# A change to a kernel

A Trainium2 kernel in raw Bass. Each change is traced through the code before it is run; then its result is given, and at the end why.

## The inputs

From the reference program:

~~~python
kernel_name = 'mk_gnn_resnorm_d2_gnn_r8_48f0ff'
~~~

The reference program's inputs, by name, type and shape:

~~~text
x: float32 [6250, 128]
src: int32 [206250]
dst: int32 [206250]
edge_attr_64: float32 [206250, 64]
L0_gnn_W_pre: float32 [320, 128]
L0_gnn_b_pre: float32 [128]
L0_gnn_W_post1: float32 [1664, 128]
L0_gnn_b_post1: float32 [128]
L0_gnn_W_post2: float32 [128, 128]
L0_gnn_b_post2: float32 [128]
L1_gnn_gcn_w: float32 [128, 128]
L1_gnn_gcn_b: float32 [128]
L1_gnn_gat_w: float32 [128, 256]
L1_gnn_att_src: float32 [2, 128]
L1_gnn_att_dst: float32 [2, 128]
L1_gnn_gat_b: float32 [128]
L1_gnn_ln_gamma: float32 [128]
L1_gnn_ln_beta: float32 [128]
~~~

## The kernel

This version passes the check below. Parts that the changes do not touch are left out, as marked.

~~~python
from contextlib import ExitStack
import concourse.bass as bass
from concourse import mybir
F32 = mybir.dt.float32
BF16 = mybir.dt.bfloat16
F16 = mybir.dt.float16
I32 = mybir.dt.int32
ALU = mybir.AluOpType
ACT = mybir.ActivationFunctionType
ds = bass.ds
N = 6250
E = 206250
NP = 6400
NB = NP // 128
CH = 512
NPR = (E + 2 * CH - 1) // (2 * CH)
NCH = 2 * NPR
EP = NCH * CH
COLS = EP // 128
W = 32
# ... lines 21 to 28 left out
WD = 6
DW = 30
DB = WD * DW
# ... lines 32 to 39 left out
KW = 64 + W
GROUPS = [(g * 512, min(512, NP - g * 512)) for g in range((NP + 511) // 512)]
class Entry:
    def __init__(self, i, o):
        self.i, self.o = i, o
    def at(self, n=0):
        return self.i + (self.o + n)
    def slot(self, m):
        return self.o % m
    def uses(self, m, n=0):
        return (self.i + (self.o + m * (1 + n))) // m
    def first(self, m):
        return isinstance(self.i, int) and self.i + self.o < m
def pipeline(eng, T, U, D, stages):
    for i in range(D):
        for lag, f in stages:
            if i >= lag:
                f(Entry(i // U * U, i % U - lag))
    with eng.bass.Fori(D, T, U, engines=bass.OrderedEngineSet([eng.engine])) as i:
        for k in range(U):
            for lag, f in stages:
                f(Entry(i, k - lag))
    for k in range(D):
        for lag, f in stages:
            if k < lag:
                f(Entry(T, k - lag))
class Chain:
    def __init__(self, eng, sem):
        self.eng, self.sem, self.n = eng, sem, 0
# ... lines 69 to 76 left out
def build(nc, d, out, upto=99):
    with ExitStack() as top:
        def sem(name):
            return top.enter_context(nc.semaphore(name))
        def sbt(stack, name, shape, dt=F32):
            return stack.enter_context(nc.sbuf_tensor(name, shape, dt))
# ... lines 83 to 89 left out
        MD = dram("MD", [NCH, 128, 12], I32)
        DF = dram("DF", [EP])
        TBI = dram("TBI", [2 * TP], I32)
        TBF = dram("TBF", [TP], F32)
        X1D = dram("X1D", [NP, 128])
        XS = dram("XS", [NP, 128])
        RPD = dram("RPD", [NP])
        VL = dram("VL", [EP + 384, 2])
        WTD = dram("WTD", [2, NR * 128])
        TAB = dram("TAB", [NP, 130])
        ADT = dram("ADT", [NP, 2])
# ... lines 101 to 104 left out
        tb = sbt(top, "tb", [128, 4 * CH], I32)
        ident = sbt(top, "ident", [128, 128])
# ... lines 107 to 112 left out
        s_sync = sem("s_sync")
        s_pad = sem("s_pad")
        l_gw = sem("l_gw")
        with ExitStack() as ph:
# ... lines 117 to 120 left out
            dn = sbt(ph, "dn", [128, COLS], I32)
            dp = sbt(ph, "dp", [128, COLS], I32)
# ... lines 123 to 127 left out
            mc = sbt(ph, "mc", [128, 3, 128, 12], I32)
            hl = sbt(ph, "hl", [128, 2, CH], I32)
            vo = sbt(ph, "vo", [128, 3, CH, 2])
            vp = sbt(ph, "vp", [128, 6])
            rows = vo[0:1, :, :, :].rearrange("a g c k -> a (g c k)")[:, 0:7 * (NCH + 1)].rearrange("a (r n) -> a r n", r=7)
            rowi = hl[0:1, :, 0:NCH + 1]
            pf = vo[:, 2, 0:NCH, 0]
            tmp = sbt(ph, "tmp", [128, 2, NPR])
            cols = sbt(ph, "cols", [128, 7])
            odd = sbt(ph, "odd", [128, 1], I32)
            tabf = sbt(ph, "tabf", [128, 2, TJ])
            tabi = sbt(ph, "tabi", [128, 2, TJ], I32)
# ... lines 140 to 180 left out
            def _(e):
                e.memset(ident[:, :], 0.0).then_inc(p_c, 1)
                e.wait_ge(p_c, 1)
                e.affine_select(out=ident[:, :], in_=ident[:, :], compare_op=ALU.not_equal, fill=1.0,
# ... lines 185 to 207 left out
                e.dma_start(tb[0:1, 0:2 * TMAX].rearrange("a (k n) -> a k n", k=2), TBI.rearrange("(a k n) -> a k n", a=1, k=2)[:, :, 0:TMAX]).then_inc(p_fin, 16)
# ... lines 209 to 211 left out
            def _(e):
                e.wait_ge(p_in, 48)
                e.wait_ge(p_c, 3)
                for b in range(NB):
# ... lines 216 to 223 left out
                    if b == 0:
                        e.wait_ge(p_rw, 1)
                        for k in range(2):
                            n = (NPR, NCH)[k]
# ... lines 228 to 230 left out
            def _(e):
                for k in range(2):
                    e.dma_start(rowi[0:1, k, 0:NCH],
                                d["lin"][1:1 + EP].rearrange("(a c b) -> a c b", a=1, b=CH)[:, :, k * (CH - 1)],
                                allow_slow_non_contiguous=True).then_inc(p_row, 16)
                def chunks(g):
                    n = min(128, NCH - g * 128)
                    e.dma_start(mc[0:n, g % 3, :, :], d["meta"][g * 128:g * 128 + n, :, :]).then_inc(p_mc[g], 16)
                chunks(0)
                e.dma_start(dn[:, :], d["lin"][1:1 + EP].rearrange("(p t) -> p t", p=128)).then_inc(p_idx, 16)
                e.dma_start(dp[:, :], d["lin"][0:EP].rearrange("(p t) -> p t", p=128)).then_inc(p_idx, 16)
                for g in range(1, 3):
                    chunks(g)
                e.wait_ge(p_c, 3)
                for k in range(8):
                    e.mul(acc[:, 3 + k // 4, k % 4 * 1600:(k % 4 + 1) * 1600], ones[:, 0:1].to_broadcast([128, 1600]), 0.0).then_inc(p_z, 1)
                for b in range(NB):
                    g = b // 5
                    e.wait_ge(p_mm, b + 1)
                    if b % 5 == 0 and g >= 2:
                        e.wait_ge(p_out[g % 2], 32 * (g // 2))
                    e.copy(stg[:, g % 2, b % 5, :], pw[b % 4][:, 0:256]).then_inc(p_ev, 1)
                for g in range(4):
                    n = min(128, NCH - g * 128)
                    e.wait_ge(p_v, g + 1)
                    e.dma_start(VL[g * 128 * CH:(g * 128 + n) * CH, :].rearrange("(c x) k -> c x k", c=n),
                                vo[0:n, g % 3, :, :]).then_inc(p_vo, 16)
                    e.dma_start(MD[g * 128:g * 128 + n, :, :], mc[0:n, g % 3, :, :]).then_inc(p_md, 16)
                    if g == 0:
                        e.wait_ge(p_md, 16)
                        chunks(3)
                e.wait_ge(p_c, 11)
                e.dma_start(VL[EP:EP + 384, :].rearrange("(p k) x -> p (k x)", k=3), vp[:, :]).then_inc(p_vp, 16)
                e.wait_ge(p_vp, 16)
                e.wait_ge(p_vo, 64)
                e.wait_ge(p_md, 64)
            @blk.vector
            def _(e):
                ch = Chain(e, p_d)
                R = lambda k: rows[0:1, k, 0:NCH]
                e.wait_ge(p_row, 32)
                ch(e.tensor_copy(R(1), rowi[0:1, 0, 0:NCH]))
                ch(e.tensor_copy(R(2), rowi[0:1, 1, 0:NCH]))
                ch(e.memset(R(6), 1.0))
                ch.sync()
                ch(e.tensor_tensor(rowi[0:1, 0, 0:NCH], R(2), R(1), ALU.subtract))
                ch.sync()
                ch(e.tensor_scalar(rowi[0:1, 1, 0:NCH], rowi[0:1, 0, 0:NCH], 5, None, ALU.arith_shift_right))
                ch.sync()
                Q = lambda k: rows[0:1, k, 0:NPR]
                ch(e.tensor_tensor(Q(3), rowi[0:1, 1, 0:NCH:2], rowi[0:1, 1, 1:NCH:2], ALU.max))
                ch.sync()
                ch(e.tensor_scalar(Q(4), Q(3), 2.0, 2.0, ALU.mult, ALU.add))
                ch.sync()
                ch(e.tensor_tensor_scan(Q(5), Q(6), Q(4), 0.0, ALU.mult, ALU.add))
# ... lines 286 to 292 stand in the diff
                    ch(e.tensor_scalar(o, o, m, m, ALU.arith_shift_right, ALU.arith_shift_left))
                    ch.sync()
                    ch(e.tensor_scalar(tb[0:1, TK + k:TK + k + 1], o, float(-TLESS), None, ALU.add))
                ch.sync()
                e.engine_nop().then_inc(p_rw, 1)
                e.wait_ge(p_bc, 2)
                e.wait_ge(p_c, 9)
                ch(e.tensor_scalar(cols[:, 4:5], cols[:, 5:6], float(WB0), float(-WB0), ALU.is_ge, ALU.mult))
                ch.sync()
                ch(e.tensor_tensor(nid[:, :], cols[:, 5:6], cols[:, 4:5], ALU.add))
                ch(e.tensor_copy(ob[:, 0, 0:NPR], pb[0][:, 0:NPR]))
                ch(e.tensor_copy(pf[:, :], pb[1][:, 0:NCH]))
                ch(e.tensor_scalar(odd[:, :], odd[:, :], 1, None, ALU.bitwise_and))
                ch.sync()
                ch(e.tensor_copy(cols[:, 6:7], odd[:, :]))
                ch(e.tensor_tensor(tmp[:, 0, 0:NPR], pf[:, 1:NCH:2], pf[:, 0:NCH:2], ALU.subtract))
                ch.sync()
                ch(e.tensor_scalar(tmp[:, 0, 0:NPR], tmp[:, 0, 0:NPR], float(-W // 2), None, ALU.add))
                ch.sync()
                ch(e.scalar_tensor_tensor(ob[:, 1, 0:NPR], tmp[:, 0, 0:NPR], cols[:, 6:7], pf[:, 0:NCH:2],
                                          ALU.mult, ALU.add))
                ch.sync()
                for j in range(TJ):
                    t = tcol[:, j:j + 1]
                    ch(e.tensor_scalar(tmp[:, 0, 0:NPR], ob[:, 0, 0:NPR], t, None, ALU.is_le))
                    ch.sync()
                    ch(e.tensor_reduce(cols[:, 0:1], tmp[:, 0, 0:NPR], mybir.AxisListType.X, ALU.add))
                    ch.sync()
                    ch(e.tensor_scalar(tabf[:, 0, j:j + 1], cols[:, 0:1], -1.0, None, ALU.add))
                    ch.sync()
                    ch(e.tensor_scalar(tmp[:, 0, 0:NPR], iotaC[:, 0:NPR], tabf[:, 0, j:j + 1], None, ALU.is_equal))
                    ch.sync()
                    for k in range(2):
                        ch(e.tensor_tensor(tmp[:, 1, 0:NPR], tmp[:, 0, 0:NPR], ob[:, k, 0:NPR], ALU.mult))
                        ch.sync()
                        ch(e.tensor_reduce(cols[:, 1 + k:2 + k], tmp[:, 1, 0:NPR], mybir.AxisListType.X, ALU.add))
                        ch.sync()
                    ch(e.tensor_tensor(cols[:, 3:4], t, cols[:, 1:2], ALU.subtract))
                    ch.sync()
                    ch(e.tensor_scalar(cols[:, 4:5], cols[:, 3:4], float(W // 2), cols[:, 2:3], ALU.mult, ALU.add))
                    ch(e.tensor_scalar(tabf[:, 0, j:j + 1], tabf[:, 0, j:j + 1], 2.0, cols[:, 6:7], ALU.mult, ALU.add))
                    ch.sync()
                    ch(e.tensor_scalar(tabf[:, 1, j:j + 1], cols[:, 4:5], float(N), None, ALU.min))
                    ch.sync()
                ch.sync()
                e.tensor_copy(tabi[:, :, :], tabf[:, :, :]).then_inc(p_tab, 1)
# ... lines 339 to 346 left out
                for g in range(4):
                    n = min(128, NCH - g * 128)
# ... lines 349 to 376 left out
        if upto < 2:
            return
        phase_n1(nc, d, locals())
        if upto < 3:
            return
        with ExitStack() as mid:
            gw = sbt(mid, "gw", [128, 128])
            gwT = sbt(mid, "gwT", [128, 2, 128])
            at = sbt(mid, "at", [128, 2, 2])
            gb = sbt(mid, "gb", [128, 3, 128])
            phase_sum(nc, d, locals())
            phase_gcn(nc, d, locals())
        if upto < 5:
            return
        phase_gat(nc, d, locals())
        phase_n3(nc, d, locals(), out)
def wait(e, s, v):
    if not isinstance(v, int) or v > 0:
        e.wait_ge(s, v)
def keep(e, regs, j, b):
    e.reg_mov(regs[j.slot(len(regs))], b)
    return b
def kept(e, regs, j):
    return e.snap(regs[j.slot(len(regs))], min_val=0, max_val=N)
def wait_sync(e, s, v, pad):
    e.wait_ge(s, v)
    e.sem_inc(pad, 1)
def load_T(e, tb, k):
    return e.value_load(tb[0:1, TK + k:TK + k + 1], min_val=NCH - TLESS, max_val=TMAX - TLESS) + TLESS
def chunk_of(e, tb, j):
    return e.value_load(tb[0:1, ds(j.at(), 1)], min_val=0, max_val=NCH - 1)
def pair_of(e, tb, j):
    return e.value_load(tb[0:1, ds(j.at(), 1)], min_val=0, max_val=NCH - 2)
def wait_pair(e, s, j, n):
    if j.o % 2 == 0:
        e.wait_ge(s[j.slot(4) // 2], n * j.uses(4))
def base_of(e, tb, j):
    return e.value_load(tb[0:1, ds(j.at() + TMAX, 1)], min_val=0, max_val=N)
def phase_l0(nc, d, v):
    sbt, pst = v["sbt"], v["pst"]
    used = []
    def sem(name):
        used.append(nc.alloc_semaphore(name=name))
        return used[-1]
    acc, baseF, tb = v["acc"], v["baseF"], v["tb"]
# ... lines 422 to 435 stand in the diff
        BS = sbt(ph, "BS", [128, 2, 2, CH])
        SN = sbt(ph, "SN", [128, 2, 2, 128])
        I2 = sbt(ph, "I2", [128, 2, W])
        Z = pst(ph, "Z", [128, CH])
        ET = [pst(ph, f"ET{k}", [128, CH]) for k in range(2)]
        SS = pst(ph, "SS", [128, 512])
        SX = pst(ph, "SX", [128, 512])
        BK = [pst(ph, f"BK{k}", [128, CH]) for k in range(2)]
        TT = pst(ph, "TT", [128, 512])
# ... lines 445 to 456 stand in the diff
        s_d2 = sem("l_d2")
        s_r = sem("l_r")
        s_a1 = sem("l_a1")
        s_p2 = sem("l_p2")
        s_p2t = sem("l_p2t")
        s_e1 = sem("l_e1")
        s_t1 = sem("l_t1")
        s_d3 = sem("l_d3")
        s_p3 = [sem(f"l_p3{a}") for a in range(2)]
        s_a2 = [sem(f"l_a2{a}") for a in range(2)]
        s_sq = sem("l_sq")
        s_p4 = sem("l_p4")
        s_e2 = sem("l_e2")
        s_d4a = sem("l_d4a")
        s_d4b = sem("l_d4b")
        s_i = sem("l_i")
        s_pool = v["s_pool"]
# ... lines 474 to 499 stand in the diff
                for h in range(2):
                    e.dma_start(WB[64:KW, k + h, :], Btab[ds(bases[h], W), :]).then_inc(l_in[r], 16)
                if not j.first(4):
                    wait_sync(e, s_zr, done, s_sync)
                e.dma_start(dstb[64:KW, two, :].rearrange("p a n -> p (a n)"),
                            DF[ds(e0, 2 * CH)].partition_broadcast(W)).then_inc(l_db[r], 16)
            def load_dst(j):
# ... lines 507 to 525 stand in the diff
                                         bass.IndirectOffsetOnAxis(ap=ms[:, k, s:s + 1], axis=0)).then_inc(l_g[k], 16)
            pipeline(e, T, U, D, [(0, gather)])
        @blk.vector
        def _(e):
            e.memset(ST[:, :, :, :], 0.0).then_inc(s_i, 1)
            e.memset(SN[:, :, :, :], 0.0).then_inc(s_i, 1)
            halves = ident[:, :].rearrange("p (a h n) -> p a h n", a=2, h=2)
            e.tensor_tensor(I2[:, :, :], halves[:, :, 0, :], halves[:, :, 1, :], ALU.add).then_inc(s_i, 1)
            e.wait_ge(s_i, 3)
            T = load_T(e, tb, 0)
            def d1(j):
                k = j.slot(4)
                wait_pair(e, l_db, j, 16)
                e.tensor_scalar(ZR[64:KW, k, :], dstb[64:KW, k, :], baseF[64:KW, ds(j.at(), 1)], nid[64:KW, 0:1],
# ... lines 540 to 548 stand in the diff
                if not j.first(4):
                    wait(e, s_p4, j.at(-3))
                e.scalar_tensor_tensor(oh[:, k, :, :], iotaW[:, 0:W].unsqueeze(1).to_broadcast([128, 8, W]),
                                       baseF[:, ds(j.at(), 1)],
                                       md[:, k, :].unsqueeze(2).to_broadcast([128, 8, W]),
                                       ALU.add, ALU.is_equal).then_inc(s_oh, 1)
            def d3(j):
                k, q = j.slot(4), j.slot(2)
                wait(e, s_p2t, j.at(1))
                wait_pair(e, l_m, j, 16)
                if not j.first(1):
                    wait(e, s_d3, j.at())
                e.tensor_tensor_scan(ST[:, q, 0, :], mm2[:, k // 2, 0, ds(k % 2 * CH, CH)], ET[q][:, :], ST[:, 1 - q, 0, CH - 1:CH],
                                     ALU.mult, ALU.max)
                e.tensor_tensor_scan(ST[:, q, 1, :], mm2[:, k // 2, 1, ds(k % 2 * CH, CH)], ET[q][:, :], ST[:, 1 - q, 1, CH - 1:CH],
                                     ALU.max, ALU.min).then_inc(s_d3, 1)
            regs = [e.alloc_register(f"l_base{k}") for k in range(4)]
            def base(j):
                keep(e, regs, j, base_of(e, tb, j))
            def d4(j, S, n, lo, turn, s_out):
                b = kept(e, regs, j)
                wait(e, s_t1, turn)
                if not j.first(1):
                    wait(e, s_out, j.at())
                a = acc[:, lo:lo + n, ds(b, W)]
                e.tensor_tensor(a, a, S, ALU.add).then_inc(s_out, 1)
            def d4a(j):
                d4(j, S1v[j.slot(2)], 3, 0, j.at(1), s_d4a)
            def d4b(j):
                d4(j, S2v[j.slot(2)], 2, 3, j.at(3), s_d4b)
            pipeline(e, T, U, D, [(6, d4a), (8, d4b), (4, base), (2, d2), (0, d1), (3, hot), (4, d3)])
        @blk.scalar
# ... lines 581 to 589 stand in the diff
                k = j.slot(4)
                wait(e, s_oh, j.at(1))
                e.copy(ohb[:, k, :, :], oh[:, k, 0:4, :]).then_inc(s_a1, 1)
            def masks(j):
                if j.o % 2:
                    return
                c = pair_of(e, tb, j)
                r = j.slot(4) // 2
                if not j.first(4):
                    wait(e, s_d3, j.at(-2))
                    e.sem_inc(s_pad, 1)
                e.dma_start(mm2[:, r, :, :], MM[:, ds(c * CH, 2 * CH)].partition_broadcast(128)).then_inc(l_m[r], 16)
            def back(j, a):
                q = j.slot(2)
                wait(e, s_p3[a], j.at(1))
                e.copy(BS[:, q, a, :], BK[a][:, :]).then_inc(s_a2[a], 1)
            def a2a(j):
                back(j, 0)
            def a2b(j):
                back(j, 1)
            def e1(j):
                wait(e, s_p2, j.at(1))
                if j.first(1):
                    e.wait_ge(s_i, 3)
                if not j.first(2):
                    wait(e, s_t1, j.at(-1))
                q = j.slot(2)
                p = slice(2 * q * W, (2 * q + 2) * W)
                e.copy(SN[p, q, :, :], SS[p, 0:256].rearrange("p (a n) -> p a n", a=2)).then_inc(s_e1, 1)
            def e2(j):
                wait(e, s_p4, j.at(1))
                wait(e, s_t1, j.at(1))
                q = j.slot(2)
                p = slice(2 * (1 - q) * W, 2 * (2 - q) * W)
                e.copy(SN[p, q, :, :], SX[p, 0:256].rearrange("p (a n) -> p a n", a=2)).then_inc(s_e2, 1)
            pipeline(e, T, U, D, [(5, e1), (2, a1), (2, masks), (3, half), (5, a2a), (5, a2b), (6, e2)])
        @blk.tensor
        def _(e):
            e.wait_ge(l_we, 64)
            e.wait_ge(s_i, 3)
            T = load_T(e, tb, 0)
            def p1(j):
                q, k = j.slot(2), j.slot(4)
                wait(e, s_zr, j.at(1))
                wait_pair(e, l_in, j, 48)
                if not j.first(1):
                    wait(e, s_d2, j.at())
                for s in range(4):
                    mm = e.matmul(Z[:, s * 128:(s + 1) * 128], ZR[0:KW, k, s * 128:(s + 1) * 128], WB[0:KW, k, :],
                                  start=True, stop=True)
                mm.then_inc(s_p1, 1)
            def p2(j):
# ... lines 642 to 653 stand in the diff
                for a in range(2):
                    t = e.matmul(TT[:, (1 + a) * 2 * W:(2 + a) * 2 * W], SN[:, j.slot(2), a, :],
                                 I2[:, :, :].rearrange("p a n -> p (a n)"), start=True, stop=True)
                return t
            def turn(j):
                wait(e, s_e1, j.at(1))
                wait(e, s_e2, j.at(-1))
                if not j.first(1):
                    wait(e, s_d4a, j.at())
                wait(e, s_d4b, j.at(-2))
                return halves(j)
            def t1(j):
                turn(j)
                wait(e, s_a1, j.at(1))
                for s in range(4):
# ... lines 669 to 675 stand in the diff
                    halves(j).then_inc(s_t1, 1)
            def p3(j, a):
                q = j.slot(2)
                if a == 0:
                    wait(e, s_d3, j.at(1))
                for s in range(4):
                    mm = e.transpose(BK[a][:, s * 128:(s + 1) * 128], ST[:, q, a, s * 128:(s + 1) * 128], ident[:, :])
                mm.then_inc(s_p3[a], 1)
            def p3a(j):
                p3(j, 0)
            def p3b(j):
                p3(j, 1)
            def p4(j):
                q, k = j.slot(2), j.slot(4)
                wait(e, s_a2[1], j.at(1))
                for s in range(4):
                    r = 2 * (1 - q) + s % 2
                    mm = e.matmul(SX[r * W:(r + 1) * W, 0:256], oh[:, k, 4 + s, :], BS[:, q, :, s * 128:(s + 1) * 128],
                                  start=(s < 2), stop=(s >= 2))
                mm.then_inc(s_p4, 1)
            pipeline(e, T, U, D, [(6, p4), (5, p3a), (5, p3b), (1, p1), (5, t1), (7, t2), (3, p2)])
    recycle(nc, used)
def steps(n, stages, before=None):
    for i in range(n + max(lag for lag, _ in stages)):
        if before is not None and i < n:
            before(i)
        for lag, f in stages:
            if 0 <= i - lag < n:
                f(i - lag)
def recycle(nc, used):
    with nc.Block() as blk:
        @blk.gpsimd
        def _(e):
            for s in used:
                e.sem_clear(s)
    for s in used:
        nc.release_semaphore(s)
def phase_n1(nc, d, v):
    sbt, pst = v["sbt"], v["pst"]
    used = []
    def sem(name):
        used.append(nc.alloc_semaphore(name=name))
        return used[-1]
    acc, ident, ones, dinv = v["acc"], v["ident"], v["ones"], v["dinv"]
    iotaW, nid, RPD = v["iotaW"], v["nid"], v["RPD"]
    X1D, XS, DQ, DEG = v["X1D"], v["XS"], v["DQ"], v["DEG"]
    NG = len(GROUPS)
    with ExitStack() as ph:
# ... lines 724 to 747 left out
        TR = [pst(ph, f"TR{k}", [128, 512]) for k in range(2)]
        XT = pst(ph, "XT", [128, 512])
# ... lines 750 to 770 left out
        s_r = sem("n_r")
# ... lines 772 to 819 left out
        def _(e):
# ... lines 821 to 887 left out
            def ee(g):
# ... lines 889 to 891 left out
                if g >= 2:
                    e.wait_ge(s_r, g - 1)
                ch(e.tensor_tensor(rr[:, g % 2, 0:n], PY[:, 0:n], xb[:, g % 2, 0:n], ALU.add))
                ch.raises(s_e)
            def f1(g):
                _, n, nb = cols(g)
                q = g % 2
                e.wait_ge(s_r, g + 1)
# ... lines 900 to 925 left out
        def _(e):
# ... lines 927 to 937 left out
            def h(g):
# ... lines 939 to 941 left out
                e.activation(hh[:, q, 0:n], hh[:, q, 0:n], ACT.Relu, bias=b1[:, 0:1])
# ... lines 943 to 956 left out
        def _(e):
            e.wait_ge(s_dv, 1)
            e.transpose(DG[:, 0:NB], nm[:, 3, :], ident[0:NB, 0:NB]).then_inc(s_tq, 1)
# ... lines 960 to 968 left out
            def r(g):
# ... lines 970 to 974 left out
                for b in range(nb):
                    mm = e.transpose(TR[q][:, b * 128:(b + 1) * 128], rr[:, q, b * 128:(b + 1) * 128], ident[:, :])
                mm.then_inc(s_r, 1)
            def s(g):
# ... lines 979 to 982 left out
                for b in range(nb):
                    o = c.start + b * 128
                    mm = e.transpose(XT[:, b * 128:(b + 1) * 128], acc[:, 0, o:o + 128], ident[:, :])
                mm.then_inc(s_s, 1)
            def b(g):
# ... lines 988 to 996 left out
                for p, t in ((1, P1[q]), (2, PP[2]), (0, PP[0])):
# ... lines 998 to 1001 left out
                    for k in range(4):
                        mm = e.matmul(t[:, 0:n], w1[:, 1 + 4 * p + k, :], agg[k],
                                      start=(p > 0 and k == 0), stop=(k == 3))
                mm.then_inc(s_b, 1)
            steps(NG, [(3, y), (4, r), (6, s), (1, b)])
    recycle(nc, used)
def phase_sum(nc, d, v):
    sbt, pst = v["sbt"], v["pst"]
    used = []
    def sem(name):
        used.append(nc.alloc_semaphore(name=name))
        return used[-1]
    acc, ident, iotaW = v["acc"], v["ident"], v["iotaW"]
    XS, RPD, VL, WTD, tb, baseF = v["XS"], v["RPD"], v["VL"], v["WTD"], v["tb"], v["baseF"]
    s_sync, s_pool = v["s_sync"], v["s_pool"]
    with ExitStack() as ph:
# ... lines 1018 to 1028 left out
        wi = sbt(ph, "wi", [128, NR], I32)
        jt = sbt(ph, "jt", [1, 4], I32)
        jf = sbt(ph, "jf", [1, 3])
        cf = sbt(ph, "cf", [1, TMAX])
        meta = sbt(ph, "metac", [128, 4, 12], I32)
        G = sbt(ph, "Gc", [128, 4, 4, 128])
        oh = sbt(ph, "ohc", [128, 4, 4, W])
        CP = [pst(ph, f"CP{k}", [128, 512]) for k in range(2)]
        OT = [pst(ph, f"OT{k}", [128, 512]) for k in range(2)]
        S = [pst(ph, f"Sc{k}", [128, 512]) for k in range(2)]
        TV = [pst(ph, f"TV{k}", [128, 512]) for k in range(2)]
        rest = acc[:, 2:5, :].rearrange("p a n -> p (a n)")
        C = [rest[:, k * NB * DB:(k + 1) * NB * DB].rearrange("p (h n) -> p h n", h=NB) for k in range(2)]
        before = rest[:, NB * DB:NB * DB + 4 * NR * RUN]
# ... lines 1043 to 1046 left out
        l_g = [v["sem"](f"c_g{k}") for k in range(4)]
        l_r = v["sem"]("c_r")
# ... lines 1049 to 1070 left out
        def entry0(e):
            return e.value_load(jt[0:1, 0:1], min_val=0, max_val=TMAX - JN - 8)
        def entries(e):
            return e.value_load(jt[0:1, 1:2], min_val=4, max_val=TMAX - JN) + JN
# ... lines 1075 to 1089 left out
        def _(e):
# ... lines 1091 to 1100 left out
            def load(x):
                k = x.slot(4)
                c = e.value_load(tb[0:1, ds(nth(e, j0, x), 1)], min_val=0, max_val=NCH - 1)
                if not x.first(4):
                    wait_sync(e, l_g[k], 64 * x.uses(4, -1), s_sync)
                    wait_sync(e, s_oh, x.at(-3), s_sync)
                e.dma_start(meta[:, k, :], d["meta"][ds(c, 1), :, :].rearrange("a p s -> (a p) s")).then_inc(l_mt[k], 16)
# ... lines 1108 to 1117 left out
        def _(e):
# ... lines 1119 to 1124 left out
            def gather(x):
                k = x.slot(4)
                wait(e, l_mt[k], 16 * x.uses(4))
                if not x.first(4):
                    wait(e, s_mm, x.at(-3))
                e.sem_inc(s_pool, 1)
                for s in range(4):
                    e.indirect_dma_start(G[:, k, s, :], None, XS,
                                         bass.IndirectOffsetOnAxis(ap=meta[:, k, s:s + 1], axis=0)).then_inc(l_g[k], 16)
# ... lines 1134 to 1147 left out
        def _(e):
# ... lines 1149 to 1168 left out
            ch(e.tensor_scalar(cf[:, :], tb[0:1, 0:TMAX], float(CH), jf[:, 1:2], ALU.mult, ALU.is_lt))
# ... lines 1170 to 1174 left out
            ch(e.tensor_tensor(jt[:, 1:2], tb[0:1, TK:TK + 1], jt[:, 0:1], ALU.subtract))
# ... lines 1176 to 1197 left out
            def pair(k, t, w):
                if t == 0:
                    e.tensor_scalar(O1[:, k, t, :], iotaD[:, 0:128], VA[:, 1, t, ds(w, 1)], None, ALU.is_equal)
                return e.tensor_scalar(O2[:, k, t, :], iotaD[:, :], VA[:, 0, t, ds(w, 1)], None, ALU.is_equal)
            def total(at, k, n, added):
                wait(e, s_ap, n)
                wait(e, s_ad, added)
                a = acc[:, 1, ds(at, DB)]
                e.tensor_tensor(a, a, OT[k][:, 0:DB], ALU.add).then_inc(s_ot, 1)
            def onehot(x):
                k = x.slot(4)
                wait(e, l_mt[k], 16 * x.uses(4))
                if not x.first(4):
                    wait(e, s_mm, x.at(-3))
                e.scalar_tensor_tensor(oh[:, k, :, :], iotaW[:, 0:W].unsqueeze(1).to_broadcast([128, 4, W]),
                                       baseF[:, ds(nth(e, j0, x), 1)],
                                       meta[:, k, 4:8].unsqueeze(2).to_broadcast([128, 4, W]),
                                       ALU.add, ALU.is_equal).then_inc(s_oh, 1)
            def add(x):
                b = e.value_load(tb[0:1, ds(nth(e, j0, x) + TMAX, 1)], min_val=0, max_val=N)
                wait(e, s_mm, x.at(1))
                if not x.first(1):
                    wait(e, s_ad, x.at())
                a = acc[:, 1, ds(b, W)]
                e.tensor_tensor(a, a, S[x.slot(2)][:, 0:W], ALU.add).then_inc(s_ad, 1)
            def entry(x):
                onehot(x)
                if not x.first(3):
# ... lines 1226 to 1253 left out
        def _(e):
# ... lines 1255 to 1262 left out
            def apart(w, k):
                wait(e, s_m2, w - 1)
                e.activation(away[:, k % 2, :], iotaD[:, 0:128], ACT.Abs, bias=VA[:, 1, 1, ds(w, 1)], scale=-1.0).then_inc(s_aw, 1)
            def onehot(w, k):
                wait(e, s_aw, w + 1)
                e.activation(O1[:, k % 4, 1, :], away[:, k % 2, :], ACT.Relu, bias=one, scale=-1.0).then_inc(s_m2, 1)
# ... lines 1269 to 1287 left out
        def _(e):
# ... lines 1289 to 1291 left out
            def apply(k, lo, hi):
                for h in range(lo, hi):
                    mm = e.matmul(OT[k][:, 0:DB], acc[:, 0, h * 128:(h + 1) * 128], C[k][:, h, :],
                                  start=(h == 0), stop=(h == NB - 1))
                if hi == NB:
                    mm.then_inc(s_ap, 1)
            def gathered(x):
                k, q = x.slot(4), x.slot(2)
                wait(e, s_oh, x.at(1))
                wait(e, l_g[k], 64 * x.uses(4))
                if not x.first(2):
                    wait(e, s_ad, x.at(-1))
                for s in range(4):
                    m = e.matmul(S[q][:, 0:W], G[:, k, s, :], oh[:, k, s, :], start=(s == 0), stop=(s == 3))
                m.then_inc(s_mm, 1)
            def entry(x):
                if not x.first(2):
                    gathered(Entry(x.i, x.o - 2))
            def block(w0, k0, b, es):
                for j in range(DW):
# ... lines 1312 to 1315 left out
                    for t in range(2):
                        mm = e.matmul(CP[q][:, 0:WD * NB], O1[:, k, t, :], O2[:, k, t, :], start=(t == 0), stop=(t == 1))
                    mm.then_inc(s_pm, 1)
# ... lines 1319 to 1327 left out
            for g in range(NR):
# ... lines 1329 to 1332 left out
                for t in range(2):
                    e.transpose(TV[g % 2][:, t * 128:(t + 1) * 128], vm[:, g, t * 128:(t + 1) * 128], ident[:, :])
                    mm = e.transpose(TV[g % 2][:, 256 + t * 128:256 + (t + 1) * 128],
                                     R[:, g, t * RUN + 1:(t + 1) * RUN:2], ident[:, :])
                mm.then_inc(s_vt, 1)
# ... lines 1338 to 1345 left out
def phase_gcn(nc, d, v):
    sem, sbt, pst = v["sem"], v["sbt"], v["pst"]
    acc, ident, ones, dinv = v["acc"], v["ident"], v["ones"], v["dinv"]
    TAB, ADT = v["TAB"], v["ADT"]
    NG = len(GROUPS)
    with ExitStack() as ph:
        gw, gwT, at, gb, w = v["gw"], v["gwT"], v["at"], v["gb"], v["l_gw"]
# ... lines 1353 to 1361 left out
        Q = [pst(ph, f"Q{k}", [128, 512]) for k in range(2)]
        HT = pst(ph, "HT", [128, 512])
        AB = pst(ph, "AB", [128, 512])
        LR = [pst(ph, f"LR{k}", [128, 512]) for k in range(2)]
        PV = AB[:, 500:504]
# ... lines 1367 to 1390 left out
        def _(e):
            e.wait_ge(w, 112)
            def score_vectors():
                for h in range(2):
                    for k in range(2):
                        mm = e.matmul(PV[:, 2 * k + h:2 * k + h + 1], gwT[:, h, :], at[:, k, h:h + 1], start=True, stop=True)
                mm.then_inc(s_pv, 1)
            def q(g):
# ... lines 1399 to 1401 left out
                for b in range(nb):
                    mm = e.matmul(Q[g % 2][:, b * 128:(b + 1) * 128], acc[:, 1, c.start + b * 128:c.start + (b + 1) * 128],
                                  gw[:, :], start=True, stop=True)
                mm.then_inc(s_q, 1)
            def t(g):
# ... lines 1407 to 1410 left out
                for b in range(nb):
                    mm = e.transpose(HT[:, b * 128:(b + 1) * 128], ts[:, g % 4, b, 0:128], ident[:, :])
                mm.then_inc(s_t, 1)
            def a(g):
# ... lines 1415 to 1422 left out
                for h in range(2):
                    mm = e.matmul(LR[h][0:1, 0:n], vv[:, 2, h:h + 1], acc[:, 1, c], start=True, stop=True)
                mm.then_inc(s_ab, 1)
# ... lines 1426 to 1431 left out
        def _(e):
# ... lines 1433 to 1481 left out
            def first(g):
                f1(g)
                if g == 0:
                    e.wait_ge(s_pv, 1)
                    ch(e.tensor_copy(vv[:, 0:2, :].rearrange("p k h -> p (k h)"), PV[:, :]))
                    ch.sync()
                    ch(e.tensor_tensor(vv[:, 2, :], vv[:, 0, :], vv[:, 1, :], ALU.add))
                    ch.raises(s_vv)
            steps(NG, [(1, f2), (0, first), (3, gg)])
# ... lines 1491 to 1526 left out
def phase_gat(nc, d, v):
    sem, sbt, pst = v["sem"], v["sbt"], v["pst"]
    acc, baseF, tb, iotaW = v["acc"], v["baseF"], v["tb"], v["iotaW"]
    ident, ones, TAB, ADT = v["ident"], v["ones"], v["TAB"], v["ADT"]
    with ExitStack() as ph:
        meta = sbt(ph, "metat", [128, 8, 12], I32)
        G = sbt(ph, "Gt", [128, 8, 4, 130])
# ... lines 1534 to 1549 left out
        MT = [pst(ph, f"MT{k}", [128, CH]) for k in range(2)]
        LT = pst(ph, "LT", [128, 512])
        NL = pst(ph, "NL", [128, 512])
        PT = [pst(ph, f"PT{k}", [128, CH]) for k in range(2)]
        SR = [pst(ph, f"SR{k}", [128, 512]) for k in range(2)]
        l_mt = [sem(f"g_mt{k}") for k in range(4)]
        l_g = [sem(f"g_g{k}") for k in range(8)]
# ... lines 1557 to 1581 left out
        s_sync = v["s_sync"]
        blk = ph.enter_context(nc.Block())
        U, D = 8, 8
        @blk.sync
        def _(e):
            T = load_T(e, tb, 1)
            def load(j):
# ... lines 1589 to 1591 left out
                c = pair_of(e, tb, j)
                bases = base_of(e, tb, j), base_of(e, tb, Entry(j.i, j.o + 1))
                if not j.first(8):
                    wait_sync(e, s_a1, j.at(-6), s_sync)
                    wait_sync(e, s_lt0, j.at(-6), s_sync)
                e.dma_start(meta[:, k:k + 2, :], d["meta"][ds(c, 2), :, :].rearrange("a p s -> p a s")).then_inc(l_mt[k // 2], 16)
                for h in range(2):
                    e.dma_start(ad[:, k + h, :], ADT[ds(bases[h], W), :].rearrange("(a n) h -> a (n h)", a=1).to_broadcast([2, 2 * W])).then_inc(l_mt[k // 2], 16)
            pipeline(e, T, U, D, [(0, load)])
        @blk.gpsimd
        def _(e):
            T = load_T(e, tb, 1)
            def gather(j):
                k = j.slot(8)
                if j.o % 2 == 0:
                    wait(e, l_mt[k // 2], 48 * j.uses(8))
                if not j.first(8):
                    wait(e, s_t5, j.at(-7))
                e.sem_inc(s_pool, 1)
                for s in range(4):
                    e.indirect_dma_start(G[:, k, s, :], None, TAB,
                                         bass.IndirectOffsetOnAxis(ap=meta[:, k, s:s + 1], axis=0)).then_inc(l_g[k], 16)
            pipeline(e, T, U, D, [(0, gather)])
        @blk.vector
        def _(e):
            e.memset(neg[:, :], -1.0).then_inc(s_i, 1)
            e.tensor_tensor(i2[:, :], ident[:, 0:2 * W], ident[:, 2 * W:4 * W], ALU.add).then_inc(s_i, 1)
            T = load_T(e, tb, 1)
            base = {}
            regs = [e.alloc_register(f"g_base{k}") for k in range(8)]
            L = lambda b: acc[0:1, 3:5, ds(b, W)]
            UD = lambda b: ((slice(0, 128), acc[:, 1:3, ds(b, W)], 0), (slice(32, 33), acc[32:33, 3:5, ds(b, W)], 4 * W))
            sr = lambda j, p, o: SR[j.slot(2)][p, o:o + 2 * W].rearrange("p (n h) -> p h n", h=2)
            def window(j):
                q = j.slot(2)
                e.tensor_scalar(iob[:, q, :], iotaW[:, 0:W], baseF[:, ds(j.at(), 1)], None, ALU.add).then_inc(s_iob, 1)
            def outside(j):
                k, q = j.slot(8), j.slot(2)
                if j.o % 2 == 0:
                    wait(e, l_mt[k // 2], 48 * j.uses(8))
                wait(e, s_iob, j.at(1))
                e.tensor_tensor(neq[:, q, :, :], iob[:, q:q + 1, :].to_broadcast([128, 4, W]),
                                meta[:, k, 4:8].unsqueeze(2).to_broadcast([128, 4, W]),
                                ALU.not_equal).then_inc(s_nq, 1)
            def masked(j):
                k, q = j.slot(8), j.slot(2)
                wait(e, l_g[k], 64 * j.uses(8))
                wait(e, s_nq, j.at(1))
                for h in range(2):
                    i = e.scalar_tensor_tensor(M[:, q, :, :, h], neq[:, q, :, :], -BIG,
                                               G[:, k, :, 128 + h:129 + h].to_broadcast([128, 4, W]),
# ... lines 1643 to 1656 left out
            def new_max(j):
                q = j.slot(2)
                base[0] = keep(e, regs, j, base_of(e, tb, j))
                wait(e, s_t2, j.at(1))
                if not j.first(1):
# ... lines 1662 to 1676 left out
            def rescale(j):
                base[1] = kept(e, regs, j)
                wait(e, s_t5, j.at(1))
                if not j.first(1):
# ... lines 1681 to 1689 left out
            pipeline(e, T, U, D, [(1, window), (3, leak), (1, outside), (2, highest), (1, masked), (2, score),
                                  (7, rescale), (2, leak_score), (7, add), (3, new_max), (3, step_max)])
        @blk.scalar
        def _(e):
            T = load_T(e, tb, 1)
            def a1(j):
                k, q = j.slot(8), j.slot(2)
                wait(e, s_mx, j.at(1))
                if not j.first(2):
# ... lines 1699 to 1703 left out
            def keep_max(j):
                b = base_of(e, tb, j)
                e.copy(acc[0:1, 3:5, ds(b, W)], ln[:, j.slot(2), 0, :].rearrange("p (n h) -> p h n", h=2)).then_inc(s_st, 1)
# ... lines 1707 to 1718 left out
            pipeline(e, T, U, D, [(5, a4), (4, a3), (2, a1), (3, a2), (3, keep_max)])
        @blk.tensor
        def _(e):
            e.wait_ge(s_i, 2)
            T = load_T(e, tb, 1)
            def t1(j):
                q = j.slot(2)
                wait(e, s_m, j.at(1))
                if not j.first(2):
                    wait(e, s_a1, j.at(-1))
                for s in range(2):
                    m = e.transpose(MT[q][:, s * 128:(s + 1) * 128],
                                    M[:, q, 2 * s:2 * s + 2, :, :].rearrange("p s n h -> p (s n h)"), ident[:, :])
                m.then_inc(s_t1, 1)
            def t2(j):
                wait(e, s_lt, j.at(1))
                e.transpose(LT[0:1, 0:4 * W], lt[:, j.slot(2), 2:3], ident[:, :]).then_inc(s_t2, 1)
# ... lines 1736 to 1739 left out
            def t4(j):
                q = j.slot(2)
                wait(e, s_ex, j.at(1))
                for s in range(2):
                    m = e.transpose(PT[q][:, s * 128:(s + 1) * 128], EX[:, q, s * 128:(s + 1) * 128], ident[:, :])
                m.then_inc(s_t4, 1)
            def t5(j):
                k, q = j.slot(8), j.slot(2)
                wait(e, s_p, j.at(1))
                if not j.first(2):
# ... lines 1750 to 1753 left out
                for s in range(4):
                    m = e.matmul(SR[q][:, 0:2 * W], G[:, k, s, 0:128], P[:, q, s * 2 * W:(s + 1) * 2 * W],
                                 start=(s == 0), stop=(s == 3))
                m.then_inc(s_t5, 1)
            pipeline(e, T, U, D, [(6, t5), (4, t4), (1, t1), (3, t3), (2, t2)])
def phase_n3(nc, d, v, out):
    sem, sbt, pst = v["sem"], v["sbt"], v["pst"]
    acc, ident, X1D = v["acc"], v["ident"], v["X1D"]
    NG, NB, R = len(GROUPS), NP // 128, 3
    with ExitStack() as ph:
# ... lines 1764 to 1830 left out
        def _(e):
            e.wait_ge(s_den, 32)
            e.transpose(DN[:, 0:2 * NB], dt[:, :], ident[0:2 * NB, 0:2 * NB]).then_inc(s_td, 1)
            e.wait_ge(w, 64)
            def mm(g):
# ... lines 1836 to 1846 left out
            steps(NG, [(0, mm)])
# ... lines 1848 to 1949 left out
def lay_out(x, src, dst, edge_attr_64, np):
# ... lines 1951 to 1955 left out
    chunks = lambda a: a.reshape(NCH, 4, 128)
    a = {
        "xT": np.concatenate([np.asarray(x).T, np.zeros((128, NP - N), np.float32)], axis=1),
        "lin": lin,
        "meta": np.concatenate([chunks(x).transpose(0, 2, 1) for x in (src, dst, lin[2:])], axis=2),
        "eft": np.concatenate([np.asarray(edge_attr_64).T, np.zeros((64, pad), np.float32)], axis=1),
    }
    return a
def arrays_of(np, i):
# ... lines 1965 to 1975 left out
    a["gatwT"] = g("L1_gnn_gat_w").T
    a["atts"] = g("L1_gnn_att_src").T
    a["attd"] = g("L1_gnn_att_dst").T
# ... lines 1979 to 1996 left out
~~~

## The check

Each version is built for the chip and then run in the instruction-level simulator with its race detector on. The run must end, and the outputs must be finite and agree with the reference within bounds. A version can fail by a data race, a semaphore race, a deadlock, NaN or inf, wrong values, a read of memory that it has not written, or a refusal by the build. The simulator fills memory that was never written with NaN and refuses most reads of bytes that still belong to an earlier tile.

## Change 1, to the kernel above

~~~diff
--- before.py
+++ after.py
@@ -286,7 +286,7 @@
                 ch.sync()
                 ch(e.tensor_tensor(Q(0), Q(5), Q(4), ALU.subtract))
                 ch.sync()
-                for k, m in ((0, 2), (1, 3)):
+                for k, m in ((0, 3), (1, 3)):
                     o = rowi[0:1, 0, k:k + 1]
                     ch(e.tensor_scalar(o, rows[0:1, 5, NPR - 1:NPR], float(2 ** m - 1), None, ALU.add))
                     ch.sync()
@@ -422,14 +422,14 @@
     ident, iotaW, nid, onesb = v["ident"], v["iotaW"], v["nid"], v["onesb"]
     Atab, Btab, MM, MD, DF = v["Atab"], v["Btab"], v["MM"], v["MD"], v["DF"]
     with ExitStack() as ph:
-        ms = sbt(ph, "ms", [128, 4, 4], I32)
+        ms = sbt(ph, "ms", [128, 8, 4], I32)
         md = sbt(ph, "md", [128, 4, 8], I32)
         ZR = sbt(ph, "ZR", [128, 4, CH])
         WB = sbt(ph, "WB", [128, 4, 128])
         dstb = tb[:, :].bitcast(F32).rearrange("p (a n) -> p a n", a=4)
         mm2 = sbt(ph, "mm2", [128, 2, 2, 2 * CH], BF16)
-        G = sbt(ph, "G", [128, 4, 4, 128])
-        EE = sbt(ph, "EE", [128, 4, 2, CH])
+        G = sbt(ph, "G", [128, 8, 4, 128])
+        EE = sbt(ph, "EE", [128, 2, 2, CH])
         oh = sbt(ph, "oh", [128, 4, 8, W])
         ohb = sbt(ph, "ohb", [128, 4, 4, W], BF16)
         ST = sbt(ph, "ST", [128, 2, 2, CH])
@@ -445,12 +445,12 @@
         S1v = [TT[:, q * W:q * W + 6 * W].rearrange("p (a n) -> p a n", a=3)[:, :, 0:W] for q in range(2)]
         S2v = [TT[:, (3 - q) * W:(7 - q) * W].rearrange("p (a n) -> p a n", a=2)[:, :, 0:W] for q in range(2)]
         l_we = sem("l_we")
-        l_ms = [sem(f"l_ms{k}") for k in range(2)]
+        l_ms = [sem(f"l_ms{k}") for k in range(4)]
         l_md = [sem(f"l_md{k}") for k in range(2)]
         l_in = [sem(f"l_in{k}") for k in range(2)]
         l_db = [sem(f"l_db{k}") for k in range(2)]
         l_m = [sem(f"l_m{k}") for k in range(2)]
-        l_g = [v["sem"](f"l_g{k}") for k in range(4)]
+        l_g = [v["sem"](f"l_g{k}") for k in range(8)]
         s_zr = sem("l_zr")
         s_oh = sem("l_oh")
         s_p1 = sem("l_p1")
@@ -474,26 +474,31 @@
         s_pad = v["s_pad"]
         s_sync = v["s_sync"]
         blk = ph.enter_context(nc.Block())
-        U, D = 4, 8
+        U, D = 8, 8
         @blk.sync
         def _(e):
             for k in range(4):
                 e.dma_start(WB[0:64, k, :], d["wpre"][256:320, :]).then_inc(l_we, 16)
             T = load_T(e, tb, 0)
-            regs = [e.alloc_register(f"l_chunk{k}") for k in range(4)]
+            regs = [e.alloc_register(f"l_chunk{k}") for k in range(8)]
+            def load_src(j):
+                if j.o % 2:
+                    return
+                k = j.slot(8)
+                c = keep(e, regs, j, pair_of(e, tb, j))
+                if not j.first(8):
+                    wait_sync(e, l_g[k], 64 * j.uses(8, -1), s_sync)
+                    wait_sync(e, l_g[k + 1], 64 * j.uses(8, -1), s_sync)
+                e.dma_start(ms[:, k:k + 2, :], d["meta"][ds(c, 2), :, 0:4].rearrange("a p s -> p a s")).then_inc(l_ms[k // 2], 16)
             def loads(j):
                 if j.o % 2:
                     return
                 o = Entry(j.i, j.o + 1)
-                c = keep(e, regs, j, pair_of(e, tb, j))
+                c = e.snap(regs[j.slot(8)], min_val=0, max_val=NCH - 2)
                 bases = base_of(e, tb, j), base_of(e, tb, o)
                 k, e0, done = j.slot(4), c * CH, j.at(-2)
                 r = k // 2
                 two = slice(k, k + 2)
-                if not j.first(4):
-                    wait_sync(e, l_g[k], 64 * j.uses(4, -1), s_sync)
-                    wait_sync(e, l_g[k + 1], 64 * j.uses(4, -1), s_sync)
-                e.dma_start(ms[:, two, :], d["meta"][ds(c, 2), :, 0:4].rearrange("a p s -> p a s")).then_inc(l_ms[r], 16)
                 if not j.first(4):
                     wait_sync(e, s_p1, done, s_sync)
                 e.dma_start(ZR[0:64, two, :].rearrange("p a n -> p (a n)"), d["eft"][:, ds(e0, 2 * CH)]).then_inc(l_in[r], 16)
@@ -507,19 +512,20 @@
                 if j.o % 2:
                     return
                 k = j.slot(4)
-                c = e.snap(regs[k], min_val=0, max_val=NCH - 2)
+                c = e.snap(regs[j.slot(8)], min_val=0, max_val=NCH - 2)
                 if not j.first(4):
                     wait_sync(e, s_oh, j.at(-2), s_sync)
                 e.dma_start(md[:, k:k + 2, :], MD[ds(c, 2), :, 4:12].rearrange("a p s -> p a s")).then_inc(l_md[k // 2], 16)
-            pipeline(e, T, U, D, [(0, loads), (2, load_dst)])
+            pipeline(e, T, U, D, [(0, load_src), (4, loads), (6, load_dst)])
         @blk.gpsimd
         def _(e):
             T = load_T(e, tb, 0)
             def gather(j):
-                k = j.slot(4)
-                wait_pair(e, l_ms, j, 16)
-                if not j.first(4):
-                    wait(e, s_d2, j.at(-3))
+                k = j.slot(8)
+                if j.o % 2 == 0:
+                    e.wait_ge(l_ms[k // 2], 16 * j.uses(8))
+                if not j.first(8):
+                    wait(e, s_r, j.at(-7))
                 e.sem_inc(s_pool, 1)
                 for s in range(4):
                     e.indirect_dma_start(G[:, k, s, :], None, Atab,
@@ -540,9 +546,9 @@
                                 ALU.subtract, ALU.is_equal).then_inc(s_zr, 1)
             def d2(j):
                 wait(e, s_p1, j.at(1))
-                wait(e, l_g[j.slot(4)], 64 * j.uses(4))
-                e.tensor_tensor(EE[:, j.slot(4), 1, :], Z[:, :],
-                                G[:, j.slot(4), :, :].rearrange("p s f -> p (s f)"), ALU.add).then_inc(s_d2, 1)
+                wait(e, l_g[j.slot(8)], 64 * j.uses(8))
+                g = G[:, j.slot(8), :, :].rearrange("p s f -> p (s f)")
+                e.tensor_tensor(g, Z[:, :], g, ALU.add).then_inc(s_d2, 1)
             def hot(j):
                 k = j.slot(4)
                 wait_pair(e, l_md, j, 16)
@@ -581,9 +587,11 @@
         def _(e):
             T = load_T(e, tb, 0)
             def a1(j):
-                q = j.slot(4)
+                q = j.slot(2)
                 wait(e, s_d2, j.at(1))
-                e.activation(EE[:, q, 0, :], EE[:, q, 1, :], ACT.Relu).then_inc(s_r, 1)
+                if not j.first(2):
+                    wait(e, s_p2, j.at(-1))
+                e.activation(EE[:, q, 0, :], G[:, j.slot(8), :, :].rearrange("p s f -> p (s f)"), ACT.Relu).then_inc(s_r, 1)
                 wait(e, s_r, j.at(1))
                 e.activation(EE[:, q, 1, :], EE[:, q, 0, :], ACT.Square).then_inc(s_sq, 1)
             def half(j):
@@ -642,12 +650,12 @@
                 q, k = j.slot(2), j.slot(4)
                 wait(e, s_sq, j.at(1))
                 for s in range(4):
-                    mm = e.transpose(ET[q][:, s * 128:(s + 1) * 128], EE[:, k, 0, s * 128:(s + 1) * 128], ident[:, :])
+                    mm = e.transpose(ET[q][:, s * 128:(s + 1) * 128], EE[:, q, 0, s * 128:(s + 1) * 128], ident[:, :])
                 mm.then_inc(s_p2t, 1)
                 wait(e, s_oh, j.at(1))
                 for s in range(4):
                     r = 2 * q + s % 2
-                    mm = e.matmul(SS[r * W:(r + 1) * W, 0:256], oh[:, k, s, :], EE[:, k, :, s * 128:(s + 1) * 128],
+                    mm = e.matmul(SS[r * W:(r + 1) * W, 0:256], oh[:, k, s, :], EE[:, q, :, s * 128:(s + 1) * 128],
                                   start=(s < 2), stop=(s >= 2))
                 mm.then_inc(s_p2, 1)
             def halves(j):
@@ -669,7 +677,7 @@
                     mm = e.matmul(TT[:, W * j.slot(2):W * j.slot(2) + W], onesb[:, :], ohb[:, j.slot(4), s, :], start=(s == 0), stop=(s == 3))
                 mm.then_inc(s_t1, 1)
             def t2(j):
-                if j.o >= -2:
+                if j.i is T and j.o >= -2:
                     wait(e, s_e2, j.at(1))
                     wait(e, s_d4a, T)
                     wait(e, s_d4b, j.at())
~~~

### Trace

1. The hunks in order.
- h1: `for k, m in ((0, 3), (1, 3))`, so tb[TK+0] is rounded to 8.
- h2: `ms` 4 to 8 slots, `G` 4 to 8, `EE` 4 to 2.
- h3: `l_ms` 2 to 4 semaphores, `l_g` 4 to 8.
- h4: `U, D = 8, 8`; 8 `l_chunk` registers; `load_src` split from `loads`.
- h5: sync lags 0/4/6; gather slots mod 8, waiting on `s_r`.
- h6: `d2` adds Z into G in place.
- h7: `a1` reads G, writes EE mod 2, and gains a wait on `s_p2`.
- h8: `p2` reads EE by `q`.
- h9: `t2` gains `j.i is T`.

2. h1. Does T fit the loop? `Fori(D, T, U)` runs 8, 16, ... and needs T divisible by 8. `tensor_scalar(o, o, m, m, arith_shift_right, arith_shift_left)` with m=3 and an addend of 7 gives that. The value equals the k=1 value, which the same `load_T` range already bounds by TMAX, so the table reaches that far. Another user is phase_sum: `jt[:, 1:2] = tb[TK] - jt[0]`. A multiple of 8 is also a multiple of 4, so the remainder modulo 4 is unchanged and the count grows by 0 or 4. Its loops are left out. The extra padding entries are ones that phase_gat already walks with `pair_of` and `base_of`.

3. h2, space. G grows by 4*4*128*4 = 8192 B, EE shrinks by 2*2*512*4 = 8192 B, and ms grows by 64 B. The net is +64 B per partition. The full total cannot be formed, because the shapes of baseF and other constants are left out. Growth is small.

4. h3, semaphores: +2 recycled and +4 from the top stack. The Trainium skill's overview gives 256 on the core, of which some are reserved. Most allocations are left out, so the total cannot be formed; no printed line comes near the bound.

5. h4, Entry arithmetic with U=8. Prologue i=0..7 gives Entry(0, i-lag), and i >= lag keeps it non-negative. Loop i=8, k=0: lag 4 gives entry 4, slot(8) = (-4)%8 = 4, slot(4) = 0, both right since i is a multiple of 8. Epilogue entries run T-lag to T-1. `uses(8)` for entry 8 is 16//8 = 2; `uses(8,-1)` is 1.

6. h4, registers. `keep` writes regs[j%8] at trip j, `loads` snaps at j+4 and `load_dst` at j+6. The next write is at trip j+8. At i=8, k=0 load_src(8) writes slot 0, loads(4) reads slot 4, load_dst(2) reads slot 2, all distinct. The epilogue reads slots 4, 6 (loads) and 2, 4, 6 (load_dst), still holding the last pairs.

7. Does load_dst(2), now in the loop, wait wrongly? `first(4)` is false for a loop value, so it waits `s_oh >= j.at(-2)` = 8-8 = 0, met at once. It protects md slots 2,3, first used here. Entry 4 waits for s_oh >= 2, entries 0 and 1. `d4b` with lag 8 already formed such a zero wait. Harmless.

8. ms reuse. load_src(8) waits l_g[0] >= 64 and l_g[1] >= 64, all four gathers of entries 0 and 1, the readers of ms slots 0,1. It increments l_ms[0] to 32; gather(8) waits 16*2 = 32, and gather(9) follows it on the same queue. Can l_ms[0] run ahead of a waiting gather? load_src(16) needs l_g[0] >= 128, which follows gather(8). Closed.

9. The `l_g` waits left `loads`. Did they guard something else? ZR[0:64] and WB are guarded by `s_p1 >= j-2`, dstb by `s_zr`, md by `s_oh`. `d1` writes ZR[64:KW] after l_db, which sync issues after its s_p1 wait. Nothing leaned on l_g.

10. h5/h6, G. gather(8) waits s_r >= 1, the Relu of entry 0, the last reader of G slot 0; in general s_r >= j-7 means a1(j-8). That Relu waited s_d2 >= j-7, so the in-place write by d2(j-8) precedes as well. d2(j) waits l_g[j%8] at 64*uses(8), the full counts of four DMAs; the DMA page asks for the full 16 of each. The next increments on that semaphore need s_r past this entry, so no wait is met by other increments.

11. Is d2 legal? Output and in1 are the same fp32 bytes at the same positions; in0 is PSUM. One PSUM input keeps the PSUM page's limit of at most one. `tensor_tensor` has no two-port mode per the VectorE page, so the split-half overlap hazard does not apply. Z is freed for p1 by `s_d2`, still awaited.

12. h7/h8, EE with two slots. a1(2) waits s_p2 >= 1. `mm.then_inc(s_p2, 1)` is on the last matmul of p2(0), after the transposes and all EE matmuls; the TensorE page states that matmuls complete in program order. Square(0), which reads EE[0,0] and writes EE[0,1], precedes through s_sq. Entries 0 and 1 are first uses. Square(j) waits s_r >= j+1 for its own Relu. p2(j) reads EE[j%2] after s_sq, both halves written.

13. Does the new s_p2 wait close a cycle? a1(n+2) is at ACT trip n+4 and needs p2(n), at PE trip n+3. That PE trip needs p4(n-3): a2b from ACT trip n+2; p3(n-2): d3 at vector trip n+2; p1(n+2): d1 at vector n+2 and d2(n+1) at vector n+3; t1(n-2): e1 first in ACT trip n+3, and d4a(n-3) at vector n+3; p2(n): s_sq from ACT n+2 and s_oh from hot(n) at vector n+3. Vector n+3 up to hot needs t1(n-3) from PE n+2, p1(n+1) from PE n+2, p4(n-4) from PE n+2, l_g, l_md and l_db. None needs ACT trip n+4. No cycle.

14. Sync cycle? Before loads(j) comes load_src(j+4), waiting for gather(j-3), which waits for Relu(j-11), whose data came from much earlier pairs. loads(j) and load_dst(j-2) keep their relative distance of 2. No cycle. Gathers 0..7 run free after their ms loads.

15. h9. With lag 7, loop offsets are now -7..0, so `j.o >= -2` alone would fire in the loop. `Entry(T, k - lag)` carries the same object passed to `pipeline`; prologue carries 0 and the loop carries its own i. So only epilogue k=5,6 fire, s_t1 ends at T+2, and d4b(T-1) waits exactly T-1+3 = T+2. Closed.

16. Other 4-slot or 2-slot items under U=8: `l_base` has base at lag 4 and d4b at lag 8, in order d4b then base within a trip, so slot reuse stays safe. ET[q] reuse is covered by p3a(j-2)'s s_d3 wait ahead of p2(j). `baseF[:, ds(j.at(), 1)]` in d1 reaches i+7 with i <= T-8, that is T-1, inside the entries; gat's window forms i+6 similarly.

17. Weighing. No printed line yields a fault. The riskiest new access is the gather DMA overwriting G after its in-place sum, closed by `wait(e, s_r, j.at(-7))`; next is EE reuse, closed by `wait(e, s_p2, j.at(-1))`. What remains is unseen: the phase_sum loop and builder limits on space, registers and semaphores. The forecast is a pass.

Verdict before the run: it passes the check (chance of passing: 85 in 100).

### Result

The version passed the check. It also gave the right result on a Trainium2 chip.

## Why change 1 passed

A near version deadlocked:

~~~text
DeadlockException: Deadlock detected!
simulate(): machine quiescent with 39 timeline(s) still parked — deadlock:
  core 0 I-1322: parked on SemWait { wait: SyncWait { sync_type: semaphore, id: 152, ant_name: Some("l_p1"), wait_mode: sem_ge_reg, wait_value: None, wait_reg: Some("SP_SP_pipeline_fori_973_i_snap_976") }, receive_overhead_ns: 0 }
  core 0 I-15991: parked on SemWait { wait: SyncWait { sync_type: semaphore, id: 157, ant_name: Some("l_p2t"), wait_mode: sem_ge_reg, wait_value: None, wait_reg: Some("DVE_tmp_1983") }, receive_overhead_ns: 11 }
[cut]
~~~

From that version to this one:

~~~diff
--- before.py
+++ after.py
@@ -678,5 +678,5 @@
                 mm.then_inc(s_t1, 1)
             def t2(j):
-                if j.o >= -2:
+                if j.i is T and j.o >= -2:
                     wait(e, s_e2, j.at(1))
                     wait(e, s_d4a, T)
~~~

The easiest place to break was `t2`, because its guard relied on the unroll. `pipeline` makes prologue entries as `Entry(i // U * U, i % U - lag)`.

With `U, D = 4, 8`, lag 7 gives its only prologue call offset 3-7 = -4, and loop offsets run -7 to -4. `j.o >= -2` therefore held only in the epilogue. With `U, D = 8, 8`, prologue trip 7 calls `t2(Entry(0, 0))`, and loop offsets reach 0.

Without `j.i is T`, that prologue call meets `wait(e, s_d4a, T)`. The tensor queue stops there, before `p2(4)`, which comes last in the trip. By then `p1` has raised `l_p1` to 7 and `p2` has raised `l_p2t` to 4.

The message fits. I-15991, parked on `l_p2t`, is likely `d3(4)`, which needs 5. I-1322, parked on `l_p1`, is likely `loads(10)`, which needs 8. `s_d4a` cannot reach T while the tensor queue is parked, so the cycle is closed. The wait on `s_d4a` itself is not in the printed part of the message.

The code decides the case: a wait for a final count that the same queue's later trips feed may stand only where the loop is over. `j.i is T` ensures this, since only the epilogue passes the object T. The two closing calls then bring `s_t1` to T+2, which `d4b(T-1)` awaits.

The trace in hindsight. The forecast was right. Step 15 decided it: it saw that loop offsets now run from -7 to 0 and that `j.i is T` confines `t2` to epilogue k=5,6. It did not say that the prologue's `Entry(0, 0)` would be the first call to block. Step 17 ranked the G and EE reuse as riskiest and left `t2` out; the near run shows a break there. Steps 2, 3 and 4 rested partly on left-out lines: the `phase_sum` loop, total space and the semaphore total. The result settles these for this build and the inputs run. The chip run also gave the right result. Removing the new `s_r` or `s_p2` wait was not run.

To carry over. When the unroll of a software pipeline changes, list the offsets each stage receives in prologue, loop and epilogue, and check every test on the offset alone. A stage that waits for a final count which its own queue's later trips feed must be unable to run before the epilogue.
